# A change to a kernel

A Trainium2 kernel in raw Bass. Each change is traced through the code before it is run; then its result is given, and at the end why.

## The inputs

The reference program's inputs, by name, type and shape:

~~~text
x: float32 [1250, 1024]
src: int32 [20000]
dst: int32 [20000]
L0_gnn_W: float32 [4, 1024, 256]
L0_gnn_a_l: float32 [4, 256]
L0_gnn_a_r: float32 [4, 256]
L0_ffn_rail_maker: float32 [4, 64, 16, 16]
L0_ffn_rail_up_proj: float32 [4, 64, 64, 16]
L0_ffn_w_cproj: float32 [1024, 16384]
L1_gnn_W: float32 [1024, 1024]
L1_gnn_b: float32 [1024]
L1_ffn_w1s: float32 [1024, 256]
L1_ffn_w2s: float32 [1024, 256]
L1_ffn_w3s: float32 [256, 1024]
L1_ffn_W1: float32 [8, 1024, 256]
L1_ffn_W2: float32 [8, 1024, 256]
L1_ffn_W3: float32 [8, 256, 1024]
L1_ffn_Wg: float32 [1024, 8]
~~~

## The kernel

This version passes the check below. Parts that the changes do not touch are left out, as marked.

~~~python
from contextlib import ExitStack
import concourse.bass as bass
from concourse import mybir
F32 = mybir.dt.float32
F32R = mybir.dt.float32r
F16 = mybir.dt.float16
I32 = mybir.dt.int32
U16 = mybir.dt.uint16
ALU = mybir.AluOpType
ACT = mybir.ActivationFunctionType
AX = mybir.AxisListType
NODES = 1250
DIM = 1024
EDGES = 20000
HEADS = 4
P = 125
TILES = NODES // P
# ... lines 18 to 20 left out
HEAD_F = DIM // HEADS
KT = DIM // 128
BANK = 512
RAILS = 64
# ... lines 25 to 37 left out
XN_UP = 256.0
# ... lines 39 to 44 left out
PICKS = 16
GATE_DOWN = 28
OUT_DOWN = 2.0 ** (GATE_DOWN - 2 * W_UP) / XN_UP
class Core:
    spent = []
    def __init__(self, nc, ctx, stage):
        self.nc, self.ctx, self.stage = nc, ctx, stage
    def sb(self, name, shape, dt):
        return self.ctx.enter_context(self.nc.sbuf_tensor(f"{self.stage}_{name}", shape, dt))
    def ps(self, name, shape):
        return self.ctx.enter_context(self.nc.psum_tensor(f"{self.stage}_{name}", shape, F32))
    def sem(self, name):
        semaphore = self.nc.alloc_semaphore(f"{self.stage}_{name}")
        self.spent.append(semaphore)
        return semaphore
# ... lines 60 to 71 left out
def opening(nc, ident, room, counts, ct, cnt, deg, indeg, X_all, x, w, a_l, a_r, z_d, el, er, src, dst, maker, up, combs, scales, spare, eps):
    OCTETS = RAILS // 8
    LATE = 6
    X = X_all[0:P]
    with ExitStack() as ctx:
# ... lines 77 to 89 left out
        begin, before = c.sb("begin", [TILES, 1], F32), c.sb("before", [TILES, TILES], F32)
# ... lines 91 to 95 left out
        warm = c.sb("warm", [1, 1], F32)
        wz = c.sb("wz", [128, KT, DIM], F32)
        rows = c.sb("rows", [128, 2, DIM], F32)
        stat = c.sb("stat", [P, TILES, 2, 6], F32)
        mean_var, std, rstd = c.sb("mean_var", [P, TILES, 2], F32), c.sb("std", [P, TILES], F32), c.sb("rstd", [P, TILES], F32)
        xn = c.sb("xn", [P, DIM], F32)
# ... lines 102 to 110 left out
        lent = room[:, 0:2 * (4096 + 4096 + 512 + 2048)].bitcast(F32)
# ... lines 112 to 124 left out
        width_set, offset_out, warm_set = c.sem("width_set"), c.sem("offset_out"), c.sem("warm_set")
# ... lines 126 to 131 left out
        stat_set, std_set, rstd_set, xn_set = c.sem("stat_set"), c.sem("std_set"), c.sem("rstd_set"), c.sem("xn_set")
# ... lines 133 to 141 left out
        with nc.Block() as block:
# ... lines 143 to 198 left out
            def _(dve):
# ... lines 200 to 244 left out
                def stats(n, lo, hi):
# ... lines 246 to 250 left out
                    for t in range(lo, hi):
                        ag = nc.vector.bn_aggr(mean_var[:, t, :], stat[:, t, :, :])
# ... lines 253 to 257 left out
                def normalise(t):
                    if t >= 1:
                        dve.wait_ge(x_turned, t)
                    nc.vector.tensor_scalar(xn[:], X[:, t, :], mean_var[:, t, 0:1], rstd[:, t:t + 1],
                                            ALU.subtract, ALU.mult).then_inc(xn_set, 1)
# ... lines 263 to 345 left out
            def _(pe):
# ... lines 347 to 378 left out
                nc.tensor.transpose(ps_z[0:TILES, 1, 0:2 * GROUPS], ends_col[:, 0:1].broadcast_to((2 * GROUPS, TILES)),
                                    ident[0:2 * GROUPS, 0:2 * GROUPS]).then_inc(ends_out, 1)
# ... lines 381 to 415 left out
            def _(act):
                def root(n, lo, hi):
                    act.wait_ge(stat_set, 2 * n + 2)
                    nc.scalar.activation(std[:, lo:hi], mean_var[:, lo:hi, 1], ACT.Sqrt, bias=eps[:]).then_inc(std_set, 1)
# ... lines 420 to 427 left out
                def z_copy(t, half):
# ... lines 429 to 432 left out
                    nc.scalar.copy(z[:, half * BANK:(half + 1) * BANK], ps_z[:, half, :]).then_inc(z_set, 1)
                act.wait_ge(warm_set, 1)
# ... lines 435 to 445 left out
                for t in range(TILES):
# ... lines 447 to 464 left out
                    for a, b in ((0, 4), (4, 8), (8, TILES)):
                        cp = nc.scalar.copy(ct[:, a:b, t * P:(t + 1) * P], ps_t[0:P, a // 4, 0:(b - a) * P]
# ... lines 467 to 469 left out
                    if t + 1 < TILES:
                        x_copy(t + 1)
                    if t == 1:
# ... lines 473 to 479 stand in the diff
    DEEP = 4
    TAKE_LAG = 3
    BANKS = 8
    with ExitStack() as ctx:
        c = Core(nc, ctx, "att")
        row_a, row_b = c.sb("row_a", [P, HEADS, NODES], F32), c.sb("row_b", [P, HEADS, NODES], F32)
        zh = c.sb("zh", [P, HEADS, TILES, ZW], F32)
        max_el, top, peak = [c.sb(n, [P, TILES, HEADS], F32) for n in ("max_el", "top", "peak")]
        col_a, col_b, el_low = [c.sb(n, [P, TILES, HEADS], F32) for n in ("col_a", "col_b", "el_low")]
        root = c.sb("root", [P, TILES], F32)
        total, inv = c.sb("total", [P, BANKS], F32), c.sb("inv", [P, BANKS], F32)
        far = c.sb("far", [P, 1], F32)
        z_in = [c.sem(f"z_in{k}") for k in range(HEADS)]
# ... lines 493 to 503 stand in the diff
                    for h in range(HEADS):
                        rows_to(sp, zh[:, h, :, 0:HEAD_F], z_d.rearrange("(t p) (h f) -> p h t f", p=P, h=HEADS)[:, h], z_in[h])
                @block.gpsimd
                def _(pool):
                    nc.gpsimd.memset(zh[:, :, :, HEAD_F:ZW], 1.0).then_inc(ones_set, 1)
                @block.vector
                def _(dve):
                    nc.vector.memset(far[:], -FAR).then_inc(far_set, 1)
                    nc.vector.tensor_scalar(el_low[:], el[:], SLOPE, None, ALU.mult)
                    for t in range(TILES):
                        dve.wait_ge(edgeless, t + 1)
                        for h in range(HEADS):
# ... lines 516 to 520 left out
                            nc.vector.tensor_tensor_reduce(junk[n % 2], row_a[:, h, :], no_edge[t % 2], 1.0, FAR,
                                                           ALU.subtract, ALU.max, max_el[:, t, h:h + 1]).then_inc(maxed, 1)
                    dve.wait_ge(maxed, HEADS * TILES)
                    nc.vector.tensor_tensor(top[:], max_el[:], er[:], ALU.add).then_inc(cols_set, 1)
# ... lines 525 to 527 left out
                    nc.vector.tensor_tensor(col_a[:], er[:], peak[:], ALU.subtract).then_inc(cols_set, 1)
                    nc.vector.scalar_tensor_tensor(col_b[:], er[:], SLOPE, peak[:], ALU.mult,
                                                   ALU.subtract).then_inc(cols_set, 1)
                    dve.wait_ge(root_set, 1)
                    nc.vector.reciprocal(dis[:], root[:]).then_inc(dis_set, 1)
                    dve.wait_ge(dis_set, 1)
                @block.scalar
                def _(act):
# ... lines 536 to 540 left out
                    def mask(t):
                        if t >= 2:
                            act.wait_ge(maxed, HEADS * (t - 1))
                        nc.scalar.activation(no_edge[t % 2], cnt[:, t, :], ACT.Relu, bias=far[:], scale=FAR).then_inc(edgeless, 1)
                    nc.scalar.activation(root[:], deg[:], ACT.Sqrt, bias=1.0).then_inc(root_set, 1)
# ... lines 546 to 551 left out
                    act.wait_ge(maxed, HEADS * TILES)
# ... lines 553 to 556 left out
                def _(pe):
                    def spread(n, col, h):
                        if n >= 2:
                            pe.wait_ge(rows_set, n - 1)
                        for t in range(TILES):
                            mm = nc.tensor.transpose(ps_row[n % 2][:, t // 4, (t % 4) * P:(t % 4 + 1) * P],
                                                     col[:, t, h:h + 1].broadcast_to((P, 128)), ident[0:P, 0:P])
                        mm.then_inc(rows_turned, 1)
                    for h in range(HEADS):
                        spread(h, el, h)
                    pe.wait_ge(cols_set, 4)
# ... lines 568 to 580 stand in the diff
            return (g * HALF_T + d) % BANKS
        with nc.Block() as block:
            @block.vector
            def _(dve):
                def argument(m):
# ... lines 586 to 589 left out
                    nc.vector.scalar_tensor_tensor(arg[m % 2], row_a[:, h, half * HALF:(half + 1) * HALF],
                                                   el[:, s, h:h + 1], low[m % 2], ALU.add, ALU.max).then_inc(arg_set, 1)
                def weigh(m):
                    h, half, s = body[m]
                    if m >= DEEP:
                        dve.wait_ge(used, m - DEEP + 1)
                    dve.wait_ge(exp_set, m + 1)
                    nc.vector.scalar_tensor_tensor(wt[m % DEEP], wexp[m % 2], 1.0,
                                                   ct[:, s, half * HALF:(half + 1) * HALF], ALU.min, ALU.mult).then_inc(wt_set, 1)
                def take(g):
                    h, half = g // 2, g % 2
                    dve.wait_ge(used, (g + 1) * TILES)
                    a = bank(g, 0)
                    runs = [(a, min(HALF_T, BANKS - a))]
                    if runs[0][1] < HALF_T:
                        runs.append((0, HALF_T - runs[0][1]))
                    for b, w in runs:
                        ins = nc.vector.tensor_scalar(total[:, b:b + w], ps_o[:, b:b + w, HEAD_F], 1e-30, None, ALU.max)
                    ins.then_inc(inv_step, 1)
                    dve.wait_ge(inv_step, 2 * g + 1)
                    for b, w in runs:
                        ins = nc.vector.reciprocal(inv[:, b:b + w], total[:, b:b + w])
                    ins.then_inc(inv_step, 1)
                    dve.wait_ge(inv_step, 2 * g + 2)
                    for d in range(HALF_T):
                        b = bank(g, d)
                        to = X[:, half * HALF_T + d, h * HEAD_F:(h + 1) * HEAD_F]
                        nc.vector.scalar_tensor_tensor(to, ps_o[:, b, 0:HEAD_F], inv[:, b:b + 1], to,
                                                       ALU.mult, ALU.add).then_inc(taken, 1)
                def pair_stats(g, d):
                    if d == 0:
                        dve.wait_ge(taken, HALF_T * (g + 1))
                    t, i = (g % 2) * HALF_T + d, g // 4
                    nc.vector.bn_stats(stat_parts[:, t, i, :], X[:, t, i * BANK:(i + 1) * BANK]).then_inc(parts_set, 1)
                for m in range(STEPS + 1):
# ... lines 625 to 628 left out
                    if m > TILES and (m - TAKE_LAG) % TILES == 0:
                        g = (m - TAKE_LAG) // TILES - 1
                        take(g)
                    for g in (2, 3, 6):
                        d = m - TAKE_LAG - (g + 1) * TILES - 1
                        if 0 <= d < HALF_T:
                            pair_stats(g, d)
                def layer_of(lo, hi):
                    for t in range(lo, hi):
                        ag = nc.vector.bn_aggr(mean_var[:, t, :], stat_parts[:, t, :, :])
# ... lines 639 to 652 stand in the diff
                    if m < STEPS:
                        h, half, s = body[m]
                        if m >= 2:
                            act.wait_ge(arg_set, m - 1)
                        nc.scalar.activation(low[m % 2], row_b[:, h, half * HALF:(half + 1) * HALF], ACT.Identity,
                                             bias=el_low[:, s, h:h + 1]).then_inc(low_set, 1)
                    if m >= 1:
                        k = m - 1
                        act.wait_ge(arg_set, k + 1)
                        if k >= 2:
# ... lines 663 to 671 stand in the diff
                for m, (h, half, s) in enumerate(body):
                    g = m // TILES
                    if half == 0 and s == 0:
                        pe.wait_ge(z_in[h], 32)
                    pe.wait_ge(wt_set, m + 1)
                    for d in range(HALF_T):
                        n = g * HALF_T + d
                        if s == 0 and n >= BANKS:
                            pe.wait_ge(taken, n - BANKS + 1)
# ... lines 681 to 687 stand in the diff
    HALF_T = TILES // 2
    WN = HALF_T * P
    UNITS = PAIRS // 2
# ... lines 691 to 703 left out
    END_AT = {"b12": (0, 1), "b11": (1, 1), "b22": (0, 0), "b21": (1, 0)}
    END_SCALE = (0, 0, 1, 1, 1, 1, 0, 0)
    A_TURN = (0, 1, 0, 1, 2, 3, 2, 3)
# ... lines 707 to 713 stand in the diff
        hid = [{n: c.sb(f"hid_{n}{k}", [128, HEADS, WN], F16) for n in ("hi", "lo")} for k in range(2)]
        acc = c.sb("acc", [128, 3, HALF_T, BANK], F32)
        acc1, acc6, acc7 = [acc[0:P, k] for k in range(3)]
        w = [{n: rooms[k][:, i * 1024:(i + 1) * 1024].bitcast(F16).rearrange("p (k d) -> p k d", k=K4)
              for i, n in enumerate(("hi", "lo"))} for k in range(2)]
        flat = [w_land[k][:].rearrange("p k d -> p (k d)") for k in range(2)]
# ... lines 720 to 734 stand in the diff
        blank, summed, top_set, step, scale_set = [c.sem(n) for n in ("acc_blank", "w_summed", "w_top_set", "scale_step", "scale_set")]
        gelu_set = {n: c.sem(f"{n}_set") for n in BLOCK}
        h_sum, s_set, t_set = c.sem("h_sum"), c.sem("s_set"), c.sem("t_set")
        a_hi_set, a_lo_set, w_hi_set, w_lo_set = [c.sem(n) for n in ("a_hi_set", "a_lo_set", "w_hi_set", "w_lo_set")]
        acc_sum, acc_used, joined = c.sem("acc_sum"), c.sem("acc_used"), c.sem("joined")
        parts_set, layer_set, std_set, new_rstd = c.sem("parts_set"), c.sem("layer_set"), c.sem("std_set"), c.sem("new_rstd")
        early_room = [combs[n][:].rearrange("p o h f -> p (o h f)").bitcast(F32) for n in ("hi", "lo")]
        late_room = [raw[n][:].rearrange("p h f -> p (h f)") for n in ("a21", "a22")]
        next_land = [r[:, k * DIM:(k + 1) * DIM] for r in early_room + late_room for k in range(2)]
        next_part = {n: w_land[k][:].rearrange("p k d -> p (k d)").bitcast(F16).rearrange("p (k d) -> p k d", k=KT)
# ... lines 745 to 747 left out
        limit, limit_two = c.sb("limit", [128, 1], F32), c.sb("limit_two", [128, 1], I32)
        next_in, row_in = [c.sem(f"next_in{k}") for k in range(KT)], c.sem("row_in")
        next_blank, next_peaks_set, next_tops_set, next_step = [c.sem(n) for n in ("next_blank", "next_peaks_set", "next_tops_set", "next_step")]
# ... lines 751 to 757 stand in the diff
            return tile.rearrange("p (a b) f -> p a b f", a=2)
        def goal(q, a, b):
            half, cols = ((None, None), (None, None), (1, 1), (None, None), (1, 0), (0, 1), (0, 0))[q]
            if half is None:
                return (acc1, acc7, None, acc6)[q][:, a:b, :]
            return X[:, half * HALF_T + a:half * HALF_T + b, cols * BANK:(cols + 1) * BANK]
        def quarter_of(half, cols):
            return X[:, half * HALF_T:(half + 1) * HALF_T, cols * BANK:(cols + 1) * BANK]
# ... lines 766 to 772 left out
        with nc.Block() as block:
            @block.sync
            def _(sp):
                def w_load(name, u, at=AT):
                    ahead, cols = at[name]
                    row_at = (2 * u + ahead) * 128
                    rows = slice(row_at, row_at + 128)
                    sp.dma_start(b_of[name], cproj.rearrange("(k r) d -> r k d", k=K4)[rows, :, cols * BANK:(cols + 1) * BANK])\
                      .then_inc(w_in[name], 16)
                def x_store(t):
                    sp.wait_ge(xt_hi_set, t + 1)
                    sp.dma_start(xt_d[0, :, t], stage[t % STAGES]["hi"].rearrange("p o f -> p (o f)")).then_inc(stored[t % STAGES], 16)
                    sp.wait_ge(xt_lo_set, t + 1)
                    sp.dma_start(xt_d[1, :, t], stage[t % STAGES]["lo"].rearrange("p o f -> p (o f)")).then_inc(stored[t % STAGES], 16)
                def comb_load(b, octet, quarter, done=None):
                    rows = slice(quarter * 32, quarter * 32 + 32)
# ... lines 789 to 792 left out
                def x_half(half, done):
                    for q in range(4):
                        sp.dma_start(xs[0][32 * q:32 * q + 32, half * WN:(half + 1) * WN].rearrange("p (t f) -> p t f", t=HALF_T),
                                     xt_d[q % 2, 0:32, half * HALF_T:(half + 1) * HALF_T, 0:P]).then_inc(done, 16)
                def x_load(b, octet, quarter):
                    for q in range(4):
                        sp.dma_start(xs[b][32 * q:32 * q + 32, :].rearrange("p (t f) -> p t f", t=TILES),
                                     xt_d[q % 2, quarter * 32:quarter * 32 + 32, :, octet * P:(octet + 1) * P]).then_inc(xs_in[b], 16)
                def next_load(lo, hi):
                    for k in range(lo, hi):
                        sp.dma_start(next_land[k], w_next[k * 128:(k + 1) * 128, :]).then_inc(next_in[k], 16)
# ... lines 804 to 818 left out
                sp.dma_start(row[:], bias.partition_broadcast(128)).then_inc(row_in, 16)
# ... lines 820 to 851 left out
            def _(pool):
# ... lines 853 to 861 left out
                pool.wait_ge(xt_turned, TILES)
# ... lines 863 to 875 left out
            def _(act):
                def x_hi(t):
                    act.wait_ge(xt_turned, t + 1)
                    if t >= STAGES:
                        act.wait_ge(stored[t % STAGES], 32)
                    nc.scalar.copy(by_four(stage[t % STAGES]["hi"]), turned(t)).then_inc(xt_hi_set, 1)
                def w_sum(name, u, spent, free):
# ... lines 883 to 889 left out
                    nc.scalar.activation(junk, b_of[name], ACT.Abs, accum_out=sums[:, k:k + 1]).then_inc(summed, 1)
                def gelu(name, j, before, room, junk_of):
# ... lines 892 to 897 left out
                    if hi - lo == 2:
                        source = ps[:, 5 + bank:7 + bank, 0:2 * W].rearrange("p a (h f) -> p a h f", h=2)
                        to = raw[name][:, :, lo * P:hi * P].rearrange("p (a h) f -> p a h f", a=2)
                    else:
                        source = ps[:, 5 + bank, 0:HEADS * P].rearrange("p (h f) -> p h f", h=HEADS)
                        to = raw[name][:, :, lo * P:hi * P]
                    nc.scalar.activation(to, source, ACT.Gelu, scale=scales["gelu"][:, 0:1]).then_inc(gelu_set[name], 1)
                def a_hi(u, q, b, piece):
# ... lines 906 to 912 left out
                    nc.scalar.activation(hid[(q + b) % 2]["hi"][:, :, PIECES[piece]], raw[SOURCE_A[q]][:, :, PIECES[piece]], ACT.Copy,
                                         scale=scales["hidden"][:, 0:1]).then_inc(a_hi_set, 1)
# ... lines 915 to 928 left out
                def end_a_hi(p):
                    n, turn = 7 * END + p, 7 * END + A_TURN[p]
                    for piece in range(2):
# ... lines 932 to 934 left out
                        nc.scalar.activation(hid[(p + 1) % 2]["hi"][:, :, PIECES[piece]], raw[END_A[p]][:, :, PIECES[piece]],
                                             ACT.Copy, scale=scales["hidden"][:, 0:1]).then_inc(a_hi_set, 1)
# ... lines 937 to 944 left out
                def next_hi(lo, hi):
                    act.wait_ge(next_scale_set, 1)
                    act.wait_ge(w_lo_set, 7 * END + 6)
# ... lines 948 to 957 stand in the diff
                        w_sum("b11", 0, "a12", None)
                    if t == 7:
                        w_sum("b22", 0, "a12", None)
# ... lines 961 to 1018 left out
                act.wait_ge(layer_set, 1)
                nc.scalar.activation(std[:, HALF_T:TILES], mean_var[:, HALF_T:TILES, 1], ACT.Sqrt, bias=eps[:]).then_inc(std_set, 1)
            @block.vector
            def _(dve):
# ... lines 1023 to 1034 stand in the diff
                    nc.vector.tensor_tensor(by_four(stage[t % STAGES]["lo"]), turned(t), by_four(stage[t % STAGES]["hi"]),
                                            ALU.subtract).then_inc(xt_lo_set, 1)
                def scale_of(k, u):
                    dve.wait_ge(top_set, 4 * u + k + 2)
                    if k == 0:
                        nc.vector.tensor_scalar(bound[:, 0:1], tops[:, 1:2], TINY, None, ALU.add).then_inc(step, 1)
                    elif k == 1:
                        nc.vector.scalar_tensor_tensor(bound[:, 1:2], tops[:, 0:1], bound[:, 0:1], tops[:, 2:3], ALU.add,
                                                       ALU.add).then_inc(step, 1)
                    else:
                        nc.vector.tensor_tensor(bound[:, 2:3], bound[:, 1:2], tops[:, 3:4], ALU.add).then_inc(step, 1)
                    dve.wait_ge(step, 6 * u + 2 * k + 1)
                    nc.vector.tensor_scalar(two[:, k:k + 1], bound[:, k:k + 1].bitcast(I32), EXPONENT, None, ALU.bitwise_and)\
                        .then_inc(step, 1)
                    dve.wait_ge(step, 6 * u + 2 * k + 2)
                    nc.vector.tensor_scalar(out_scale[:, k:k + 1], two[:, k:k + 1].bitcast(F32), scales["out"][:, 0:1], None, ALU.mult)
                    nc.vector.tensor_scalar(w_scale[:, k:k + 1], two[:, k:k + 1], -1.0, float(INVERT + (W_UP << 23)), ALU.mult,
                                            ALU.add).then_inc(scale_set, 1)
# ... lines 1053 to 1063 left out
                def end_a_lo(p):
                    part, turn = hid[(p + 1) % 2], 7 * END + A_TURN[p]
                    for piece in range(2):
                        dve.wait_ge(a_hi_set, 2 * turn + piece + 1)
                        nc.vector.scalar_tensor_tensor(part["lo"][:, :, PIECES[piece]], raw[END_A[p]][:, :, PIECES[piece]],
                                                       scales["hidden"][:, 0:1], part["hi"][:, :, PIECES[piece]],
                                                       ALU.mult, ALU.subtract).then_inc(a_lo_set, 1)
                def end_w_lo(p):
                    part, k = w[(p + 1) % 2], END_SCALE[p]
                    dve.wait_ge(w_hi_set, 7 * END + W_TURN[p] + 1)
                    nc.vector.scalar_tensor_tensor(part["lo"], b_of[END_W[p]], w_scale[:, k:k + 1].bitcast(F32), part["hi"],
                                                   ALU.mult, ALU.subtract).then_inc(w_lo_set, 1)
                def end_take(p, a, b):
# ... lines 1077 to 1079 left out
                    to = X[:, half * HALF_T + a:half * HALF_T + b, cols * BANK:(cols + 1) * BANK]
                    nc.vector.scalar_tensor_tensor(to, ps[0:P, a:b, :], out_scale[0:P, k:k + 1], to, ALU.mult,
                                                   ALU.add).then_inc(acc_used, 1)
                def join(to, extra, done):
                    if done:
                        dve.wait_ge(joined, done)
                    nc.vector.tensor_tensor(to, to, extra, ALU.add).then_inc(joined, 1)
                def a_lo(u, q, b, piece):
# ... lines 1088 to 1090 left out
                    nc.vector.scalar_tensor_tensor(part["lo"][:, :, PIECES[piece]], raw[SOURCE_A[q]][:, :, PIECES[piece]],
                                                   scales["hidden"][:, 0:1], part["hi"][:, :, PIECES[piece]],
                                                   ALU.mult, ALU.subtract).then_inc(a_lo_set, 1)
                def w_lo(u, q, b):
# ... lines 1095 to 1097 left out
                    nc.vector.scalar_tensor_tensor(part["lo"], b_of[SOURCE_W[q]], w_scale[:, k:k + 1].bitcast(F32), part["hi"],
                                                   ALU.mult, ALU.subtract).then_inc(w_lo_set, 1)
                def s3(u):
                    dve.wait_ge(gelu_set["a21"], 3 * u + 3)
                    dve.wait_ge(a_lo_set, 14 * u + 4)
                    nc.vector.tensor_tensor(raw["a11"][:], raw["a11"][:], raw["a21"][:], ALU.subtract).then_inc(s_set, 1)
# ... lines 1104 to 1107 left out
                def s2(u):
                    dve.wait_ge(a_lo_set, 14 * u + 6)
                    nc.vector.tensor_tensor(raw["a11"][:], raw["a22"][:], raw["a11"][:], ALU.subtract).then_inc(s_set, 1)
                def s4(u):
                    dve.wait_ge(gelu_set["a12"], 3 * u + 3)
                    dve.wait_ge(a_lo_set, 14 * u + 10)
                    nc.vector.tensor_tensor(raw["a11"][:], raw["a12"][:], raw["a11"][:], ALU.subtract).then_inc(s_set, 1)
                def t3(u):
# ... lines 1116 to 1118 left out
                    nc.vector.tensor_tensor(b_of["b22"], b_of["b22"], b_of["b12"], ALU.subtract).then_inc(t_set, 1)
                def t1(u):
                    dve.wait_ge(t_set, 4 * u + 1)
                    nc.vector.tensor_tensor(b_of["b12"], b_of["b12"], b_of["b11"], ALU.subtract).then_inc(t_set, 1)
# ... lines 1123 to 1126 left out
                def t4(u):
                    dve.wait_ge(w_in["b21"], 16 * u + 16)
                    dve.wait_ge(w_lo_set, 7 * u + 4)
                    nc.vector.tensor_tensor(b_of["b11"], b_of["b21"], b_of["b11"], ALU.subtract).then_inc(t_set, 1)
                def take(u, q, a, b):
                    n, k = 7 * u + q, SCALE[q]
                    dve.wait_ge(acc_sum, 5 * n + b + 10)
                    to = goal(q, a, b)
                    nc.vector.scalar_tensor_tensor(to, ps[0:P, a:b, :], out_scale[0:P, k:k + 1], to, ALU.mult,
                                                   ALU.add).then_inc(acc_used, 1)
# ... lines 1137 to 1145 left out
                def next_scale_of():
# ... lines 1147 to 1161 left out
                    nc.vector.tensor_scalar(next_scales["h_up"][:], limit_two[:], -1.0, float(INVERT + (H_UP << 23)), ALU.mult, ALU.add)
                    nc.vector.tensor_scalar(next_scales["h_down"][:], limit_two[:].bitcast(F32), 2.0 ** -H_UP, None, ALU.mult)
                def next_lo(lo, hi):
                    for k in range(lo, hi):
                        dve.wait_ge(next_hi_set, k + 1)
                        nc.vector.scalar_tensor_tensor(next_part["lo"][:, k, :], next_land[k],
                                                       next_scales["w_up"][:, 0:1].bitcast(F32), next_part["hi"][:, k, :],
                                                       ALU.mult, ALU.subtract).then_inc(next_lo_set, 1)
                def parts_of(t, half):
                    nc.vector.bn_stats(stat_parts[:, t, half, :], X[:, t, half * BANK:(half + 1) * BANK]).then_inc(parts_set, 1)
                def layer_of(lo, hi):
                    for t in range(lo, hi):
# ... lines 1174 to 1194 stand in the diff
                dve.wait_ge(blank, 1)
                def body(u, b, left):
                    for q in range(7):
# ... lines 1198 to 1270 left out
                dve.wait_ge(parts_set, TILES)
# ... lines 1272 to 1281 left out
                dve.wait_ge(std_set, 1)
                nc.vector.reciprocal(rstd[:, HALF_T:TILES], std[:, HALF_T:TILES]).then_inc(new_rstd, 1)
# ... lines 1284 to 1292 left out
                parts_of(4, 1)
                dve.wait_ge(parts_set, 2 * TILES)
            @block.tensor
# ... lines 1296 to 1309 stand in the diff
                    bank, lo, hi = PARTS[j]
                    wide = (hi - lo) * P
                    if j == 2:
# ... lines 1313 to 1315 left out
                    for h in range(HEADS):
                        at = 5 + bank + (h // 2 if hi - lo == 2 else 0)
                        col = (h % 2) * wide if hi - lo == 2 else h * wide
                        mm = nc.tensor.matmul(ps[:, at, col:col + wide], cm[pair][:, h, :],
# ... lines 1320 to 1356 left out
                pe.wait_ge(xt_lo_set, TILES)
# ... lines 1358 to 1398 left out
def graph_layer(nc, X, mean_var, rstd, ident, w_land, w_part, row, scales, counts, dis, indeg, combs, stat_parts, std, eps,
                own, own_scales, Wg, w1s, w2s, w3s):
    RING = 3
    HALF_T = TILES // 2
    ORDER = list(range(HALF_T, TILES)) + list(range(HALF_T))
    with ExitStack() as ctx:
        c = Core(nc, ctx, "graph")
        xn = [c.sb(f"xn{k}", [P, DIM], F32) for k in range(2)]
        xt = [{n: c.sb(f"xt_{n}{k}", [128, KT, P], F16) for n in ("hi", "lo")} for k in range(2)]
        mixed = c.sb("mixed", [P, 2, BANK], F32)
        cnt = [c.sb(f"cnt{k}", [P, TILES, P], U16) for k in range(RING)]
# ... lines 1410 to 1423 left out
        rstd_up = c.sb("rstd_up", [P, TILES], F32)
# ... lines 1425 to 1440 left out
        rstd_set = c.sem("rstd_set")
        xn_set, turned, xt_hi_set, xt_lo_set = c.sem("xn_set"), c.sem("xt_turned"), c.sem("xt_hi_set"), c.sem("xt_lo_set")
# ... lines 1443 to 1446 left out
        parts_set, layer_set, std_set, new_rstd = c.sem("parts_set"), c.sem("layer_set"), c.sem("std_set"), c.sem("new_rstd")
        late_layer, late_std, late_rstd = c.sem("late_layer"), c.sem("late_std"), c.sem("late_rstd")
# ... lines 1449 to 1456 left out
        with nc.Block() as block:
# ... lines 1458 to 1541 left out
            def _(dve):
                def normalise(t):
                    if t >= 2:
                        dve.wait_ge(turned, t - 1)
                    at = ORDER[t]
                    nc.vector.tensor_scalar(xn[t % 2][:], X[:, at, :], mean_var[:, at, 0:1], rstd_up[:, at:at + 1],
                                            ALU.subtract, ALU.mult).then_inc(xn_set, 1)
                def x_lo(t):
                    dve.wait_ge(xt_hi_set, t + 1)
                    for a in range(2):
                        sub = nc.vector.tensor_tensor(xt[t % 2]["lo"][:, 4 * a:4 * a + 4, :], ps_x[a][:, :, 0:P],
                                                      xt[t % 2]["hi"][:, 4 * a:4 * a + 4, :], ALU.subtract)
                    sub.then_inc(xt_lo_set, 1)
# ... lines 1555 to 1577 left out
                def large_rows():
                    dve.wait_ge(large_sum, 1)
                    sums = ps_z[2][0:PICKS, BANK:BANK + 1]
# ... lines 1581 to 1621 left out
                for t in range(HALF_T):
                    ag = nc.vector.bn_aggr(mean_var[:, t, :], stat_parts[:, t, :, :])
# ... lines 1624 to 1767 left out
def experts(nc, X, mean_var, rstd, ident, own_w1g, own_w2, own_w3, own_scales, W1, W2, W3, xn_d, out):
    TE = [P, TILES, EXPERTS]
    RING = 3
    XN = 3
    with ExitStack() as ctx:
# ... lines 1773 to 1775 left out
        xn = [c.sb(f"xn{k}", [P, DIM], F32) for k in range(XN)]
# ... lines 1777 to 1815 left out
        xt_lo_set, gt_lo_set = c.sem("xt_lo_set"), c.sem("gt_lo_set")
        up_in, down_in = [c.sem(f"up_in{k}") for k in range(RING)], [c.sem(f"down_in{k}") for k in range(RING)]
        xn_set, xn_stored = c.sem("xn_set"), [c.sem(f"xn_stored{k}") for k in range(XN)]
# ... lines 1819 to 1828 left out
        with nc.Block() as block:
# ... lines 1830 to 1943 left out
            def _(dve):
# ... lines 1945 to 1951 left out
                def normalise(t):
                    if t >= XN:
                        dve.wait_ge(turned, 2 * (t - XN) + 2)
                        dve.wait_ge(xn_stored[t % XN], 32 * (t // XN))
                    nc.vector.tensor_scalar(xn[t % XN][:], X[:, t, :], mean_var[:, t, 0:1], rstd[:, t:t + 1],
                                            ALU.subtract, ALU.mult).then_inc(xn_set, 1)
# ... lines 1958 to 1970 left out
                def x_lo(u):
                    for h in range(2):
                        dve.wait_ge(xt_set, 2 * u + h + 1)
                        nc.vector.scalar_tensor_tensor(own_xt[u % 2]["lo"][:, 4 * h:4 * h + 4, :], ps_t[h][:, :, 0:P], XN_UP,
                                                       own_xt[u % 2]["hi"][:, 4 * h:4 * h + 4, :], ALU.mult,
                                                       ALU.subtract).then_inc(xt_lo_set, 1)
# ... lines 1977 to 2169 left out
def program(nc, out, x, src, dst, W0, a_l, a_r, maker, up, cproj, W1g, b1g, w1s, w2s, w3s, W1, W2, W3, Wg):
# ... lines 2171 to 2174 left out
    z_d = scratch("z_d", (NODES, DIM))
    xn_d = scratch("xn_d", (NODES, DIM))
    xt_d = scratch("xt_d", (2, 128, TILES, RAILS // 8 * P), F16)
    with ExitStack() as ctx:
        keep = Core(nc, ctx, "keep")
        X_all = keep.sb("X", [128, TILES, DIM], F32)
        X = X_all[0:P]
        ident = keep.sb("ident", [128, 128], F32)
        mean_var, rstd = keep.sb("mean_var", [P, TILES, 2], F32), keep.sb("rstd", [P, TILES], F32)
        el, er = keep.sb("el", [P, TILES, HEADS], F32), keep.sb("er", [P, TILES, HEADS], F32)
# ... lines 2185 to 2190 stand in the diff
        comb_hi = keep.sb("comb_hi", [128, RAILS // 8, HEADS, 128], F16)
        part_of = [room[:].bitcast(F16) for room in spare]
        shared_w1 = {n: part_of[0][:, i * KT * (INTER + EXPERTS):(i + 1) * KT * (INTER + EXPERTS)].rearrange("p (k f) -> p k f", k=KT)
# ... lines 2194 to 2196 left out
        shared_w3 = {n: comb_hi[:].rearrange("p o h f -> p (o h f)")[:, i * 2 * DIM:(i + 1) * 2 * DIM].rearrange("p (k d) -> p k d", k=2)
# ... lines 2198 to 2200 left out
        own_scales = {n: keep.sb(f"own_{n}", [128, 1], F32) for n in ("gelu", "gate", "out")}
        early = ctx.enter_context(ExitStack())
        c = Core(nc, early, "early")
        combs = {"hi": comb_hi, "lo": c.sb("comb_lo", [128, RAILS // 8, HEADS, 128], F16)}
        with ExitStack() as counting:
            c = Core(nc, counting, "counts")
# ... lines 2207 to 2213 stand in the diff
        w_part = {n: w_land[k][:].rearrange("p k d -> p (k d)").bitcast(F16).rearrange("p (k d) -> p k d", k=KT)
# ... lines 2215 to 2221 stand in the diff
        recycle(nc)
        experts(nc, X, mean_var, rstd, ident, shared_w1, shared_w2, shared_w3, own_scales, W1, W2, W3, xn_d, out)
def kernel(x, src, dst, L0_gnn_W, L0_gnn_a_l, L0_gnn_a_r, L0_ffn_rail_maker, L0_ffn_rail_up_proj, L0_ffn_w_cproj,
# ... lines 2225 to 2252 left out
~~~

## The check

Each version is built for the chip and then run in the instruction-level simulator with its race detector on. The run must end, and the outputs must be finite and agree with the reference within bounds. A version can fail by a data race, a semaphore race, a deadlock, NaN or inf, wrong values, a read of memory that it has not written, or a refusal by the build. The simulator fills memory that was never written with NaN and refuses most reads of bytes that still belong to an earlier tile.

## Change 1, to the kernel above

~~~diff
--- before.py
+++ after.py
@@ -473,7 +473,7 @@
                         act.wait_ge(scale_step, 3)
                         nc.scalar.activation(combs["hi"][:].rearrange("p o h f -> p (o h f)"), comb.rearrange("p o f -> p (o f)"),
                                              ACT.Copy, scale=up_scale[:, 0:1].bitcast(F32)).then_inc(hi_set, 1)
-def attention(nc, X, ident, ct, cnt, z_d, el, er, deg, dis, stat_parts, spare, mean_var, std, rstd, eps):
+def attention(nc, X, ident, ct, cnt, z_d, el, er, deg, dis, stat_parts, spare, mean_var, std, rstd, rstd_up, eps, ps):
     HALF_T = TILES // 2
     HALF = HALF_T * P
     ZW = HEAD_F + 1
@@ -493,11 +493,10 @@
         edgeless, maxed, cols_set = c.sem("edgeless"), c.sem("maxed"), c.sem("cols_set")
         rows_turned, rows_set, far_set = c.sem("rows_turned"), c.sem("rows_set"), c.sem("far_set")
         ones_set, root_set, dis_set = c.sem("ones_set"), c.sem("root_set"), c.sem("dis_set")
-        with ExitStack() as inner:
-            ci = Core(nc, inner, "rows")
+        with ExitStack():
             no_edge = [spare[k][0:P, 0:NODES] for k in range(2)]
             junk = [spare[k][0:P, NODES:NODES + NODES // 2].bitcast(mybir.dt.bfloat16) for k in range(2)]
-            ps_row = [ci.ps(f"ps_row{k}", [128, 3, BANK]) for k in range(2)]
+            ps_row = [ps[:, 3 * k:3 * k + 3, :] for k in range(2)]
             with nc.Block() as block:
                 @block.sync
                 def _(sp):
@@ -568,13 +567,15 @@
                     for h in range(HEADS):
                         spread(HEADS + 2 * h, col_a, h)
                         spread(HEADS + 2 * h + 1, col_b, h)
-        spare = cnt[:].rearrange("p t d -> p (t d)").bitcast(F32)
-        pieces = [spare[:, k * HALF:(k + 1) * HALF] for k in range(6 + DEEP)]
+        cells = cnt[:].rearrange("p t d -> p (t d)").bitcast(F32)
+        pieces = [cells[:, k * HALF:(k + 1) * HALF] for k in range(6 + DEEP)]
         low, arg, wexp, wt = pieces[0:2], pieces[2:4], pieces[4:6], pieces[6:6 + DEEP]
         low_set, arg_set, exp_set, wt_set = c.sem("low_set"), c.sem("arg_set"), c.sem("exp_set"), c.sem("wt_set")
         used, taken, inv_step = c.sem("wt_used"), c.sem("att_taken"), c.sem("inv_step")
         parts_set, layer_set, std_set, rstd_set = c.sem("parts_set"), c.sem("layer_set"), c.sem("std_set"), c.sem("rstd_set")
-        ps_o = c.ps("ps_o", [P, BANKS, BANK])
+        xn = [spare[1][0:P, k * DIM:(k + 1) * DIM] for k in range(2)]
+        xn_set = c.sem("xn_set")
+        ps_o = ps[0:P]
         body = [(h, half, s) for h in range(HEADS) for half in range(2) for s in range(TILES)]
         STEPS = len(body)
         def bank(g, d):
@@ -639,14 +640,15 @@
                     ag.then_inc(layer_set, 1)
                 dve.wait_ge(parts_set, 3 * HALF_T)
                 layer_of(0, HALF_T)
-                take(7)
-                for d in range(HALF_T):
-                    pair_stats(7, d)
-                dve.wait_ge(parts_set, 4 * HALF_T)
-                layer_of(HALF_T, TILES)
                 dve.wait_ge(std_set, 1)
-                nc.vector.reciprocal(rstd[:], std[:]).then_inc(rstd_set, 1)
+                nc.vector.reciprocal(rstd[:, 0:HALF_T], std[:, 0:HALF_T]).then_inc(rstd_set, 1)
                 dve.wait_ge(rstd_set, 1)
+                nc.vector.tensor_scalar(rstd_up[:, 0:HALF_T], rstd[:, 0:HALF_T], XN_UP, None, ALU.mult).then_inc(rstd_set, 1)
+                dve.wait_ge(rstd_set, 2)
+                for t in range(2):
+                    nc.vector.tensor_scalar(xn[t], X[:, t, :], mean_var[:, t, 0:1], rstd_up[:, t:t + 1],
+                                            ALU.subtract, ALU.mult).then_inc(xn_set, 1)
+                dve.wait_ge(xn_set, 2)
             @block.scalar
             def _(act):
                 for m in range(STEPS + 1):
@@ -663,9 +665,7 @@
                             act.wait_ge(wt_set, k - 1)
                         nc.scalar.activation(wexp[k % 2], arg[k % 2], ACT.Exp).then_inc(exp_set, 1)
                 act.wait_ge(layer_set, 1)
-                nc.scalar.activation(std[:, 0:HALF_T], mean_var[:, 0:HALF_T, 1], ACT.Sqrt, bias=eps[:])
-                act.wait_ge(layer_set, 2)
-                nc.scalar.activation(std[:, HALF_T:TILES], mean_var[:, HALF_T:TILES, 1], ACT.Sqrt, bias=eps[:]).then_inc(std_set, 1)
+                nc.scalar.activation(std[:, 0:HALF_T], mean_var[:, 0:HALF_T, 1], ACT.Sqrt, bias=eps[:]).then_inc(std_set, 1)
             @block.tensor
             def _(pe):
                 pe.wait_ge(ones_set, 1)
@@ -681,7 +681,7 @@
                         mm = nc.tensor.matmul(ps_o[:, bank(g, d), 0:ZW], wt[m % DEEP][:, d * P:(d + 1) * P],
                                               zh[:, h, s, :], start=(s == 0), stop=(s == TILES - 1))
                     mm.then_inc(used, 1)
-def rails(nc, X, mean_var, rstd, ident, combs, scales, cproj, stat_parts, w_land, row, next_scales, w_next, bias, std, eps, rooms, xt_d):
+def rails(nc, X, mean_var, rstd, rstd_up, ident, combs, scales, cproj, stat_parts, w_land, row, next_scales, w_next, bias, std, eps, rooms, xt_d, ps):
     W = 2 * P
     K4 = HEADS
     OCTETS = RAILS // 8
@@ -707,7 +707,7 @@
     W_TURN = (0, 1, 2, 3, 2, 3, 4, 5)
     with ExitStack() as ctx:
         c = Core(nc, ctx, "rails")
-        rstd_up = c.sb("rstd_up", [P, TILES], F32)
+        total, inv = c.sb("total", [P, HALF_T], F32), c.sb("inv", [P, HALF_T], F32)
         xs = [c.sb(f"xs{k}", [128, NODES], F16) for k in range(2)]
         cm = [c.sb(f"cm{k}", [128, HEADS, 128], F16) for k in range(2)]
         raw = {n: c.sb(f"raw_{n}", [128, HEADS, WN], F32) for n in BLOCK}
@@ -720,15 +720,16 @@
         b_of = {n: flat[i // 2][:, (i % 2) * 2048:(i % 2 + 1) * 2048].rearrange("p (k d) -> p k d", k=K4)
                 for i, n in enumerate(("b11", "b12", "b22", "b21"))}
         lent = acc[:].rearrange("p a t d -> p (a t d)")
-        xn = [lent[0:P, k * DIM:(k + 1) * DIM] for k in range(2)]
+        xn = [rooms[1][0:P, k * DIM:(k + 1) * DIM] for k in range(2)] + [lent[0:P, 0:DIM]]
         stage = [{n: lent[:, 2 * DIM + (2 * k + i) * 500:2 * DIM + (2 * k + i + 1) * 500].bitcast(F16)
                   .rearrange("p (o f) -> p o f", o=OCTETS) for i, n in enumerate(("hi", "lo"))} for k in range(STAGES)]
         sums, tops = c.sb("sums", [128, 4], F32), c.sb("tops", [128, 4], F32)
         bound, two = c.sb("bound", [128, 3], F32), c.sb("two", [128, 3], I32)
         w_scale, out_scale = c.sb("w_scale", [128, 3], I32), c.sb("out_scale", [128, 3], F32)
         warm, warm_set = c.sb("warm", [128, 1], F32), c.sem("warm_set")
-        ps = c.ps("ps", [128, 8, BANK])
-        rstd_set, xn_set, xt_turned, xt_hi_set, xt_lo_set = [c.sem(n) for n in ("rstd_set", "xn_set", "xt_turned", "xt_hi_set", "xt_lo_set")]
+        inv_step, taken, late_parts = c.sem("inv_step"), c.sem("att_taken"), c.sem("late_parts")
+        late_layer, late_std, late_rstd = c.sem("late_layer"), c.sem("late_std"), c.sem("late_rstd")
+        xn_set, xt_turned, xt_hi_set, xt_lo_set = [c.sem(n) for n in ("xn_set", "xt_turned", "xt_hi_set", "xt_lo_set")]
         xs_in, w_in = [c.sem(f"xs_in{k}") for k in range(2)], {n: c.sem(f"{n}_in") for n in AT}
         first_in = c.sem("first_in")
         stored = [c.sem(f"xt_stored{k}") for k in range(STAGES)]
@@ -751,7 +752,7 @@
         next_scale_set, next_hi_set, next_lo_set = c.sem("next_scale_set"), c.sem("next_hi_set"), c.sem("next_lo_set")
         act_tick, pool_tick = c.sem("act_tick"), c.sem("pool_tick")
         def turn_bank(t):
-            return 2 * (t % 4) if t < HALF_T else 2 * ((t - HALF_T) % 2)
+            return 2 * t if t < 4 else 2 * (t % 2)
         def turned(t):
             return ps[:, turn_bank(t):turn_bank(t) + 2, 0:4 * P].rearrange("p a (b f) -> p a b f", f=P)
         def by_four(tile):
@@ -948,10 +949,13 @@
                     for k in range(lo, hi):
                         nc.scalar.activation(next_part["hi"][:, k, :], next_land[k], ACT.Copy,
                                              scale=next_scales["w_up"][:, 0:1].bitcast(F32)).then_inc(next_hi_set, 1)
-                act.wait_ge(warm_set, 1)
-                nc.scalar.activation(warm[:], warm[:], ACT.Gelu)
                 for t in range(TILES - 1):
                     x_hi(t)
+                    if t == 4:
+                        act.wait_ge(late_layer, 1)
+                        nc.scalar.activation(std[:, HALF_T:TILES], mean_var[:, HALF_T:TILES, 1], ACT.Sqrt, bias=eps[:]).then_inc(late_std, 1)
+                        act.wait_ge(warm_set, 1)
+                        nc.scalar.activation(warm[:], warm[:], ACT.Gelu)
                     if t == 3:
                         w_sum("b12", 0, "a12", None)
                     if t == 5:
@@ -1023,12 +1027,34 @@
                 dve.sem_inc(a_lo_set, 2)
                 dve.sem_inc(acc_used, 3)
                 nc.vector.memset(warm[:], 0.0).then_inc(warm_set, 1)
-                nc.vector.tensor_scalar(rstd_up[:], rstd[:], XN_UP, None, ALU.mult).then_inc(rstd_set, 1)
-                dve.wait_ge(rstd_set, 1)
+                def attention_out():
+                    sums = ps[0:P, 3:8, :]
+                    nc.vector.tensor_scalar(total[:], sums[:, :, HEAD_F], 1e-30, None, ALU.max).then_inc(inv_step, 1)
+                    dve.wait_ge(inv_step, 1)
+                    nc.vector.reciprocal(inv[:], total[:]).then_inc(inv_step, 1)
+                    dve.wait_ge(inv_step, 2)
+                    for d in range(HALF_T):
+                        to = X[:, HALF_T + d, (HEADS - 1) * HEAD_F:HEADS * HEAD_F]
+                        nc.vector.scalar_tensor_tensor(to, sums[:, d, 0:HEAD_F], inv[:, d:d + 1], to, ALU.mult, ALU.add).then_inc(taken, 1)
+                def late_stats():
+                    dve.wait_ge(taken, HALF_T)
+                    for t in range(HALF_T, TILES):
+                        nc.vector.bn_stats(stat_parts[:, t, 1, :], X[:, t, BANK:2 * BANK]).then_inc(late_parts, 1)
+                def late_layer_of():
+                    dve.wait_ge(late_parts, HALF_T)
+                    for t in range(HALF_T, TILES):
+                        ag = nc.vector.bn_aggr(mean_var[:, t, :], stat_parts[:, t, :, :])
+                    ag.then_inc(late_layer, 1)
+                def late_rstd_of():
+                    dve.wait_ge(late_std, 1)
+                    nc.vector.reciprocal(rstd[:, HALF_T:TILES], std[:, HALF_T:TILES]).then_inc(late_rstd, 1)
+                    dve.wait_ge(late_rstd, 1)
+                    nc.vector.tensor_scalar(rstd_up[:, HALF_T:TILES], rstd[:, HALF_T:TILES], XN_UP, None, ALU.mult).then_inc(late_rstd, 1)
+                    dve.wait_ge(late_rstd, 2)
                 def normalise(t):
-                    if t >= 2:
-                        dve.wait_ge(xt_turned, t - 1)
-                    nc.vector.tensor_scalar(xn[t % 2], X[:, t, :], mean_var[:, t, 0:1], rstd_up[:, t:t + 1],
+                    if t >= 3:
+                        dve.wait_ge(xt_turned, t - 2)
+                    nc.vector.tensor_scalar(xn[t % 3], X[:, t, :], mean_var[:, t, 0:1], rstd_up[:, t:t + 1],
                                             ALU.subtract, ALU.mult).then_inc(xn_set, 1)
                 def x_lo(t):
                     dve.wait_ge(xt_hi_set, t + 1)
@@ -1174,21 +1200,35 @@
                         ag = nc.vector.bn_aggr(mean_var[:, t, :], stat_parts[:, t, :, :])
                     ag.then_inc(layer_set, 1)
                 nc.vector.memset(next_peaks[:], 0.0).then_inc(next_blank, 1)
-                normalise(0)
-                normalise(1)
-                for t in range(TILES - 1):
-                    x_lo(t)
-                    if t + 2 < TILES:
-                        normalise(t + 2)
-                    if t == 7:
-                        scale_of(0, 0)
+                attention_out()
+                normalise(2)
+                x_lo(0)
+                normalise(3)
+                x_lo(1)
+                late_stats()
+                normalise(4)
+                x_lo(2)
+                late_layer_of()
+                x_lo(3)
+                late_rstd_of()
+                normalise(5)
+                normalise(6)
+                x_lo(4)
+                normalise(7)
+                x_lo(5)
+                normalise(8)
+                x_lo(6)
+                normalise(9)
+                x_lo(7)
+                scale_of(0, 0)
+                x_lo(8)
                 w_lo(0, 0, 0)
                 x_lo(TILES - 1)
                 a_lo(0, 0, 0, 0)
                 t3(0)
                 a_lo(0, 0, 0, 1)
                 scale_of(1, 0)
-                dve.wait_ge(xn_set, TILES)
+                dve.wait_ge(xn_set, TILES - 2)
                 nc.vector.tensor_tensor(quarter_of(0, 1), quarter_of(0, 1), quarter_of(1, 1), ALU.subtract)
                 w_lo(0, 1, 0)
                 s3(0)
@@ -1296,14 +1336,17 @@
             def _(pe):
                 pe.sem_inc(acc_sum, 10)
                 def turn(t):
-                    pe.wait_ge(xn_set, t + 1)
-                    if t == 4:
-                        pe.wait_ge(xt_lo_set, 1)
-                    if t >= HALF_T:
-                        pe.wait_ge(xt_lo_set, max(HALF_T, t - 1))
+                    if t >= 2:
+                        pe.wait_ge(xn_set, t - 1)
+                    if t == 1:
+                        pe.wait_ge(taken, HALF_T)
+                    if 4 <= t <= 5:
+                        pe.wait_ge(xt_lo_set, t - 3)
+                    if t >= 6:
+                        pe.wait_ge(xt_lo_set, t - 1)
                     for k in range(KT):
                         mm = nc.tensor.transpose(ps[:, turn_bank(t) + k // 4, (k % 4) * P:(k % 4 + 1) * P],
-                                                 xn[t % 2][:, k * 128:(k + 1) * 128], ident[0:P, 0:P])
+                                                 xn[t % 3][:, k * 128:(k + 1) * 128], ident[0:P, 0:P])
                     mm.then_inc(xt_turned, 1)
                 def hidden(name, j, before, turns):
                     pair, half = BLOCK[name]
@@ -2185,6 +2228,7 @@
         dis = keep.sb("dis", [P, TILES], F32)
         stat_parts = keep.sb("stat_parts", [P, TILES, 2, 6], F32)
         scales = {n: keep.sb(f"scale_{n}", [128, 1], F32) for n in ("gelu", "hidden", "out")}
+        rstd_up = keep.sb("rstd_up", [P, TILES], F32)
         deg, indeg = keep.sb("deg", [P, TILES], F32), keep.sb("indeg", [P, TILES], F32)
         std, eps = keep.sb("std", [P, TILES], F32), keep.sb("eps", [P, 1], F32)
         spare = [keep.sb("own_w1g", [128, KT * (INTER + EXPERTS)], F32), keep.sb("own_w2", [128, KT * INTER], F32)]
@@ -2207,7 +2251,9 @@
             room = c.sb("room", [128, 2 * TILES * NODES], U16)
             ct, cnt = [room[0:P, k * TILES * NODES:(k + 1) * TILES * NODES].rearrange("p (t d) -> p t d", t=TILES) for k in range(2)]
             opening(nc, ident, room, counts, ct, cnt, deg, indeg, X_all, x, W0, a_l, a_r, z_d, el, er, src, dst, maker, up, combs, scales, spare, eps)
-            attention(nc, X, ident, ct, cnt, z_d, el, er, deg, dis, stat_parts, spare, mean_var, std, rstd, eps)
+            wide = ctx.enter_context(ExitStack())
+            ps = Core(nc, wide, "wide").ps("ps", [128, 8, BANK])
+            attention(nc, X, ident, ct, cnt, z_d, el, er, deg, dis, stat_parts, spare, mean_var, std, rstd, rstd_up, eps, ps)
         recycle(nc)
         c = Core(nc, early, "carried")
         w_land = [c.sb(f"w_land{k}", [128, HEADS, DIM], F32) for k in range(2)]
@@ -2215,7 +2261,8 @@
                   for k, n in enumerate(("hi", "lo"))}
         row = c.sb("row", [128, DIM], F32)
         next_scales = {n: c.sb(n, [128, 1], I32 if n.endswith("up") else F32) for n in ("w_up", "w_down", "h_up", "h_down")}
-        rails(nc, X, mean_var, rstd, ident, combs, scales, cproj, stat_parts, w_land, row, next_scales, W1g, b1g, std, eps, spare, xt_d)
+        rails(nc, X, mean_var, rstd, rstd_up, ident, combs, scales, cproj, stat_parts, w_land, row, next_scales, W1g, b1g, std, eps, spare, xt_d, ps)
+        wide.close()
         graph_layer(nc, X, mean_var, rstd, ident, w_land, w_part, row, next_scales, counts, dis, indeg, combs, stat_parts, std, eps,
                     own, own_scales, Wg, w1s, w2s, w3s)
         early.close()
~~~

### Trace

1. Hunks in order.
 - The `attention` signature gains `rstd_up` and `ps`.
 - `ps_row` becomes views of `ps` banks 0-2 and 3-5.
 - `spare` is no longer shadowed (`cells`). `xn` is two slices of `spare[1]`, there is a new `xn_set`, and `ps_o = ps[0:P]`.
 - The DVE tail loses `take(7)`, `pair_stats(7, d)` and `layer_of(HALF_T, TILES)`. It gains `rstd_up[:, 0:5]` and `xn[0..1]`. The ACT tail keeps only the lower half of `std`.
 - In `rails`, the local `rstd_up` goes, and `total` and `inv` come. `xn` gets three slots: `rooms[1]` twice, and `lent[0:P, 0:DIM]`. The local PSUM tensor goes and six semaphores come.
 - `turn_bank` changes. ACT takes the late root after `x_hi(4)`.
 - DVE gets `attention_out`, `late_stats`, `late_layer_of`, `late_rstd_of`, and a hand-unrolled order.
 - PE `turn` gets new waits.
 - In `program`, `rstd_up` is kept and an 8-bank `ps` lives in `wide` until after `rails`.

2. PSUM lifetime. `opening` has ended before `wide` opens, assuming its PSUM is scoped by its own `ExitStack` as printed. `ps` takes 8 × 2 KiB, the full 16 KiB. `attention` and `rails` now print no other PSUM allocation, and `wide.close()` precedes `graph_layer`. No second tensor competes.

3. Which banks hold the last group? `bank(7, d) = (35 + d) % 8` gives 3, 4, 5, 6, 7. `sums = ps[0:P, 3:8, :]` has the same five banks in the same d order, with the row sum at column `HEAD_F` = 256. The target `X[:, HALF_T + d, 768:1024]` matches h = 3, half = 1.

4. Statistics. In the body, `pair_stats` for g = 6 has d = m - 74, so m = 74..78 covers all five. Together g = 2, 3, 6 give `parts_set` 15, which `dve.wait_ge(parts_set, 3 * HALF_T)` needs. Group 3 wrote `stat_parts[:, 5:10, 0]`. `late_stats` writes `[:, 5:10, 1]` after `taken` 5, and `late_layer_of` waits for `late_parts` 5. Both halves exist before `bn_aggr`.

5. Early xn. X tiles 0 and 1 are final once `taken` reaches 35, which `pair_stats(6, 0)` awaits. `mean_var[:, 0:5]` is complete through `layer_set` → ACT → `std_set`. `rstd` is awaited at 1 and `rstd_up` at 2. `xn[t]` occupies columns 0:1024 and 1024:2048 of `spare[1]`; the existing `w` views of `rooms[k]` already span 2048 columns. `dve.wait_ge(xn_set, 2)` finishes the writes before the block ends. No other printed access in this block touches `spare[1]`.

6. Does anything wait for the last matmuls? Removed `take(7)` held `dve.wait_ge(used, 80)`. PE now ends on `mm.then_inc(used, 1)` with no waiter for 80, and `attention_out` reads banks 3..7 without one. The order rests on the end of `nc.Block()` plus `recycle(nc)`, whose body is left out. Tile's loop back edge is described as a drain plus all-engine barriers made of drain and wait. The Trainium skill (PSUM page) says a drain waits for the engine to go fully idle, while a sequencer-only nop does not. If the block exit drains PE and the other engines wait for that drain, both the data and the `used` increment are settled; if neither it nor `recycle` does so, this is a data race. The printed lines do not decide it, and this stays the main risk.

7. PE turns. Banks for t = 0..9 are 0,2,4,6,0,2,0,2,0,2 (pairs).
 - `turn(0)` writes 0-1, disjoint from 3-7.
 - `turn(1)` writes 2-3 after `taken` 5.
 - `turn(2)` and `turn(3)` follow in PE order.
 - `turn(4)` waits for lo 1 (tile 0 gone from bank 0); `turn(5)` waits for lo 2 (tile 1 from bank 2).
 - `turn(6)` waits for 5, `turn(7)` for 6, `turn(8)` for 7, `turn(9)` for 8: each names exactly the tile two earlier.
 `x_lo` follows `x_hi` of the same tile through `xt_hi_set`, so ACT's read of the bank is over too.

8. Can `hidden` outputs in banks 5-7 overtake tiles 2 and 3? `turn(5)` formerly waited for lo 5 and now waits for lo 2. The placement of `hidden` calls is left out. Its input is loaded by `x_half`, which reads `xt_d` tiles 0..4; correct data needs `x_store(4)` and therefore `xt_lo_set` 5. Any `hidden` using properly loaded data is after those evacuations.

9. xn slots. `turn(t)` for t ≥ 2 waits for `xn_set` t - 1; the first increment is `normalise(2)`, so `turn(2)` needs 1 and `turn(9)` needs 8. `normalise(t)` waits for `xt_turned` t - 2, meaning turn t - 3, the previous user of slot t % 3, has finished. The quarter subtraction waits for `xn_set` 8, all eight normalisations in `rails`.

10. `rooms[1]` is also `w[1]`. Tile 9 uses slot 0, so `w[1]` must not be written before turn 9 completes. The w_hi code is left out. Pool has a printed `pool.wait_ge(xt_turned, TILES)` ahead of its later work, and the first w part is `w[0]` in `rooms[0]`. `lent[0:DIM]` stays clear of `stage`, which begins at 2 × DIM.

11. Deadlock, by hand.
 - `x_lo(0)` needs turn 0, which has no wait.
 - `x_lo(1)` needs turn 1, hence `taken` 5, issued earlier.
 - `x_lo(2)` needs `normalise(2)`; `x_lo(3)` needs `normalise(3)`.
 - `late_rstd_of` waits for ACT after `x_hi(4)`. That needs turn 4: xn 3 from `normalise(4)` and lo 1, both earlier. ACT's `late_layer` wait is met before it.
 - Stage reuse: `stored >= 32` is a single round, so it fits five stages, and `x_hi(4)` then has no store wait.
 - `x_lo(5)` needs xn 4 and lo 2; `x_lo(6)` needs xn 5 and lo 5; `x_lo(7)` needs xn 6 and lo 6; `x_lo(8)` needs xn 7 and lo 7; `x_lo(9)` needs xn 8 and lo 8. Every producer is earlier on DVE. No cycle appears.

12. Late scale. `late_std` 1 precedes the reciprocal, `late_rstd` 1 precedes the product, and `late_rstd` 2 precedes `normalise(5)`. The [P, 1] operands read afterwards are completed writes, which matters because the VectorE page says the pipeline drain does not make a same-engine read-after-write safe. `inv_step` 1 and 2 serve `total` and `inv` likewise.

13. Legality and space. `scalar_tensor_tensor` has one PSUM tensor input and one SBUF tensor, all starting at partition 0. Growth in `rails` is `rstd_up` kept (40 B) plus `total` and `inv` (40 B) minus the old `rstd_up` (40 B), so 40 B. The large printed tensors there are 40000 raw, 20000 hid, 30720 acc, 32768 w_land, 40960 X, 16384 combs, 4096 row, 7048 xs and cm, about 16.6 KB spare. That is near 208600 B of about 212,800 B. Some tensors are left out, so the total cannot be closed, but 40 B is unlikely to cross the limit.

14. Weighing. Banks, counts, slots and statistics agree by hand. The riskiest new access is the read of `ps[0:P, 3:8, :]` with no wait on `used`; nothing printed inside the engine streams closes it, only the block boundary and `recycle`. A boundary that drains every engine is the likelier reading, which makes a pass the forecast, with a data race on those banks as the alternative.

Verdict before the run: it passes the check (chance of passing: 66 in 100).

### Result

The version passed the check.

## Why change 1 passed

A near version read memory that it had not written, or went out of bounds:

~~~text
RuntimeError: Attempt to read data for psum tensor rails_ps (id: 7) accessed memory that's potentially conflicting with
  - att_ps_o (line 55, 
~~~

From that version to this one (the hunks that bear on the fault; 2 others are left out):

~~~diff
--- before.py
+++ after.py
@@ -494,9 +494,8 @@
         rows_turned, rows_set, far_set = c.sem("rows_turned"), c.sem("rows_set"), c.sem("far_set")
         ones_set, root_set, dis_set = c.sem("ones_set"), c.sem("root_set"), c.sem("dis_set")
-        with ExitStack() as inner:
-            ci = Core(nc, inner, "rows")
+        with ExitStack():
             no_edge = [spare[k][0:P, 0:NODES] for k in range(2)]
             junk = [spare[k][0:P, NODES:NODES + NODES // 2].bitcast(mybir.dt.bfloat16) for k in range(2)]
-            ps_row = [ci.ps(f"ps_row{k}", [128, 3, BANK]) for k in range(2)]
+            ps_row = [ps[:, 3 * k:3 * k + 3, :] for k in range(2)]
             with nc.Block() as block:
                 @block.sync
@@ -577,5 +576,5 @@
         xn = [spare[1][0:P, k * DIM:(k + 1) * DIM] for k in range(2)]
         xn_set = c.sem("xn_set")
-        ps_o = c.ps("ps_o", [P, BANKS, BANK])
+        ps_o = ps[0:P]
         body = [(h, half, s) for h in range(HEADS) for half in range(2) for s in range(TILES)]
         STEPS = len(body)
@@ -729,5 +728,4 @@
         w_scale, out_scale = c.sb("w_scale", [128, 3], I32), c.sb("out_scale", [128, 3], F32)
         warm, warm_set = c.sb("warm", [128, 1], F32), c.sem("warm_set")
-        ps = c.ps("ps", [128, 8, BANK])
         inv_step, taken, late_parts = c.sem("inv_step"), c.sem("att_taken"), c.sem("late_parts")
         late_layer, late_std, late_rstd = c.sem("late_layer"), c.sem("late_std"), c.sem("late_rstd")
@@ -2254,5 +2252,7 @@
             ct, cnt = [room[0:P, k * TILES * NODES:(k + 1) * TILES * NODES].rearrange("p (t d) -> p t d", t=TILES) for k in range(2)]
             opening(nc, ident, room, counts, ct, cnt, deg, indeg, X_all, x, W0, a_l, a_r, z_d, el, er, src, dst, maker, up, combs, scales, spare, eps)
-            attention(nc, X, ident, ct, cnt, z_d, el, er, deg, dis, stat_parts, spare, mean_var, std, rstd, rstd_up, eps)
+            wide = ctx.enter_context(ExitStack())
+            ps = Core(nc, wide, "wide").ps("ps", [128, 8, BANK])
+            attention(nc, X, ident, ct, cnt, z_d, el, er, deg, dis, stat_parts, spare, mean_var, std, rstd, rstd_up, eps, ps)
         recycle(nc)
         c = Core(nc, early, "carried")
@@ -2262,5 +2262,6 @@
         row = c.sb("row", [128, DIM], F32)
         next_scales = {n: c.sb(n, [128, 1], I32 if n.endswith("up") else F32) for n in ("w_up", "w_down", "h_up", "h_down")}
-        rails(nc, X, mean_var, rstd, rstd_up, ident, combs, scales, cproj, stat_parts, w_land, row, next_scales, W1g, b1g, std, eps, spare, xt_d)
+        rails(nc, X, mean_var, rstd, rstd_up, ident, combs, scales, cproj, stat_parts, w_land, row, next_scales, W1g, b1g, std, eps, spare, xt_d, ps)
+        wide.close()
         graph_layer(nc, X, mean_var, rstd, ident, w_land, w_part, row, next_scales, counts, dis, indeg, combs, stat_parts, std, eps,
                     own, own_scales, Wg, w1s, w2s, w3s)
~~~

The most fragile access is `sums = ps[0:P, 3:8, :]` in `attention_out`: `rails` reads PSUM that no instruction of `rails` has written. The last writer is the attention matmul into `ps_o[:, bank(g, d), 0:ZW]`. For g = 7, `bank` gives 3, 4, 5, 6, 7, exactly the banks read.

In the near version `attention` wrote its own tensor, `c.ps("ps_o", [P, BANKS, BANK])`, and `rails` allocated another, `c.ps("ps", [128, 8, BANK])`. The message names that pair: a read of `rails_ps` met bytes belonging to `att_ps_o`. The instruction is not named; the first read in `attention_out`, the `tensor_scalar` over `sums[:, :, HEAD_F]`, is likely.

Here one tensor is allocated before `attention`, `ps_o = ps[0:P]` is a view of it, `rails` receives it, and `wide.close()` comes after `rails`. `ps_row` becomes a view too, since `ps` fills all 16 KiB of PSUM per partition. The deciding rule is the checker's: most reads, through a new tensor, of bytes that still belong to an earlier one are refused.

No printed wait asks for `used` 80. That order rests on the block's end or on `recycle`, whose body is left out; the race detector reported nothing. `turn(1)`, the first turn to reach bank 3, waits for `taken` 5.

On a chip. No chip run of this version is shown, and a pass in the simulator leaves that open.

The trace in hindsight. The forecast was right. Steps 2 and 3 decided it: one `ps` spans both stages, and banks 3 to 7 are the ones written for g = 7. The trace never said that the read needs the writer's own tensor, which is what the near version lacked. Step 6 left open whether the block's end or `recycle` drains PE; the pass settles this for the simulator only, and the mechanism stays unseen. Step 10's first use of `w[0]`, step 11's five stages and step 13's total rest on left-out lines; the pass shows that the build fitted and no race was found there.

To carry over. When a change moves the read of a PSUM result into a later stage, check that the reader uses the tensor the matmuls wrote, that it stays allocated until the read, and that the later stage's first overwrite of each bank waits for that read.
